# A change to a kernel

A Trainium2 kernel in Tile for eight cores. Each change is traced through the code before it is run; then its result is given, and at the end why.

## The reference

~~~python
import numpy as np
import jax
import jax.numpy as jnp
def _softmax(x, axis=-1):
    return jax.nn.softmax(x, axis=axis)
def _gelu(x):
    return jax.nn.gelu(x, approximate=True)
def _silu(x):
    return jax.nn.silu(x)
def _sigmoid(x):
    return jax.nn.sigmoid(x)
def _layernorm(x, axis=-1, eps=1e-05):
    m = jnp.mean(x, axis=axis, keepdims=True)
    v = jnp.var(x, axis=axis, keepdims=True)
    return (x - m) / jnp.sqrt(v + eps)
def _scatter_add(tgt, idx, src, axis=0):
    return tgt.at[idx].add(src)
def _segment_sum(src, seg, n):
    return jax.ops.segment_sum(src, seg, n)
kernel_name = 'mk_xattn_ffn_d1_seqx_r2_bac3b0'
def setup_float32(seed: int=0):
    np.random.seed(seed)
    _w = jnp.asarray
    def _rec_inputs():
        import jax
        import jax.numpy as jnp
        _rk = jax.random.key(0)
        x = -0.0002928 + 1 * jax.random.normal(jax.random.fold_in(_rk, 1), (8, 512, 512), jnp.float32)
        _lenS = 512 - jax.random.randint(jax.random.fold_in(_rk, 7), (8,), 0, max(1, 512 // 4) + 1, jnp.int32)
        _lenS2 = 512 - jax.random.randint(jax.random.fold_in(_rk, 8), (8,), 0, max(1, 512 // 4) + 1, jnp.int32)
        _ctx_1024P = jax.random.normal(jax.random.fold_in(_rk, 11), (8, 16, 512), jnp.float32)
        _ctx_1024c = jax.random.dirichlet(jax.random.fold_in(_rk, 511), 0.3 * jnp.ones((16,), jnp.float32), (8, 512))
        _ctx_1024t = jnp.einsum('bsk,bkd->bsd', _ctx_1024c, _ctx_1024P)
        _ctx_1024t = _ctx_1024t * jax.lax.rsqrt(jnp.mean(jnp.square(_ctx_1024t)) + 1e-12) * 0.953939
        ctx_1024 = -1.39393e-06 + 0.999914 * (_ctx_1024t + 0.3 * jax.random.normal(jax.random.fold_in(_rk, 611), (8, 512, 512), jnp.float32))
        return (x, ctx_1024)
    x, ctx_1024 = _rec_inputs()
    def _L0_xattn_setup():
        import jax, jax.numpy as jnp
        import numpy as np
        B, T, N_EMBD, N_HEAD = (2, 1024, 512, 16)
        HEAD = N_EMBD // N_HEAD
        WINDOW = 64
        key = jax.random.key(0)
        kq, kk, kv, kw = jax.random.split(key, 4)
        q = jax.random.normal(kq, (B, T, N_EMBD), dtype=jnp.float32)
        k = jax.random.normal(kk, (B, T, N_EMBD), dtype=jnp.float32)
        v = jax.random.normal(kv, (B, T, N_EMBD), dtype=jnp.float32)
        W_proj = jax.random.normal(kw, (N_EMBD, N_EMBD), dtype=jnp.float32) * (1.0 / np.sqrt(N_EMBD))
        b_proj = jnp.zeros((N_EMBD,), dtype=jnp.float32)
        return {'q': q, 'k': k, 'v': v, 'W_proj': W_proj, 'b_proj': b_proj}
    _L0_xattn_all = _L0_xattn_setup()
    _L0_xattn_in = {k: v for k, v in _L0_xattn_all.items() if k in ('W_proj', 'b_proj')}
    del _L0_xattn_all
    def _L0_ffn_setup():
        import jax, jax.numpy as jnp
        import numpy as np
        from jax import lax
        T, B, I, M, O = (128, 64, 512, 512, 512)
        def _xavier(key, shape):
            fan_out, fan_in = shape
            limit = float(np.sqrt(6.0 / (fan_in + fan_out)))
            return jax.random.uniform(key, shape, jnp.float32, -limit, limit)
        key = jax.random.key(0)
        ks = jax.random.split(key, 9)
        x = jax.random.normal(ks[0], (T, B, I), jnp.float32)
        return {'x': x, 'wf': _xavier(ks[1], (M, I)), 'uf': _xavier(ks[2], (M, M)), 'bf': jnp.zeros((M,), jnp.float32), 'wi': _xavier(ks[3], (M, I)), 'ui': _xavier(ks[4], (M, M)), 'bi': jnp.zeros((M,), jnp.float32), 'wc': _xavier(ks[5], (M, I)), 'uc': _xavier(ks[6], (M, M)), 'bc': jnp.zeros((M,), jnp.float32), 'wo': _xavier(ks[7], (O, I)), 'uo': _xavier(ks[8], (O, M)), 'bo': jnp.zeros((O,), jnp.float32), 'in_c': jnp.zeros((M,), jnp.float32)}
    _L0_ffn_all = _L0_ffn_setup()
    _L0_ffn_in = {k: v for k, v in _L0_ffn_all.items() if k in ('wf', 'uf', 'bf', 'wi', 'ui', 'bi', 'wc', 'uc', 'bc', 'wo', 'uo', 'bo', 'in_c')}
    del _L0_ffn_all
    return {'x': x, 'ctx_1024': ctx_1024, 'L0_xattn_W_proj': _L0_xattn_in['W_proj'], 'L0_xattn_b_proj': _L0_xattn_in['b_proj'], 'L0_ffn_wf': _L0_ffn_in['wf'], 'L0_ffn_uf': _L0_ffn_in['uf'], 'L0_ffn_bf': _L0_ffn_in['bf'], 'L0_ffn_wi': _L0_ffn_in['wi'], 'L0_ffn_ui': _L0_ffn_in['ui'], 'L0_ffn_bi': _L0_ffn_in['bi'], 'L0_ffn_wc': _L0_ffn_in['wc'], 'L0_ffn_uc': _L0_ffn_in['uc'], 'L0_ffn_bc': _L0_ffn_in['bc'], 'L0_ffn_wo': _L0_ffn_in['wo'], 'L0_ffn_uo': _L0_ffn_in['uo'], 'L0_ffn_bo': _L0_ffn_in['bo'], 'L0_ffn_in_c': _L0_ffn_in['in_c']}
def reference_float32(x, ctx_1024, L0_xattn_W_proj, L0_xattn_b_proj, L0_ffn_wf, L0_ffn_uf, L0_ffn_bf, L0_ffn_wi, L0_ffn_ui, L0_ffn_bi, L0_ffn_wc, L0_ffn_uc, L0_ffn_bc, L0_ffn_wo, L0_ffn_uo, L0_ffn_bo, L0_ffn_in_c):
    import jax
    import jax.numpy as jnp
    def _L0_xattn_ref(q, k, v, W_proj, b_proj):
        import jax, jax.numpy as jnp
        import numpy as np
        B, T, N_EMBD, N_HEAD = (2, 1024, 512, 16)
        HEAD = N_EMBD // N_HEAD
        WINDOW = 64
        Bsz, Tlen, _ = q.shape
        qh = q.reshape(Bsz, Tlen, N_HEAD, HEAD).transpose(0, 2, 1, 3)
        kh = k.reshape(Bsz, Tlen, N_HEAD, HEAD).transpose(0, 2, 1, 3)
        vh = v.reshape(Bsz, Tlen, N_HEAD, HEAD).transpose(0, 2, 1, 3)
        scale = 1.0 / np.sqrt(HEAD)
        scores = jnp.einsum('bhqd,bhkd->bhqk', qh, kh) * scale
        idx = jnp.arange(Tlen)
        dist = jnp.abs(idx[None, :] - idx[:, None])
        scores = jnp.where(dist[None, None] > WINDOW, -jnp.inf, scores)
        attn = jax.nn.softmax(scores, axis=-1)
        y = jnp.einsum('bhqk,bhkd->bhqd', attn, vh)
        y = y.transpose(0, 2, 1, 3).reshape(Bsz, Tlen, N_EMBD)
        return y @ W_proj.T + b_proj
    def _L0_ffn_ref(x, wf, uf, bf, wi, ui, bi, wc, uc, bc, wo, uo, bo, in_c):
        import jax, jax.numpy as jnp
        import numpy as np
        from jax import lax
        T, B, I, M, O = (128, 64, 512, 512, 512)
        def _xavier(key, shape):
            fan_out, fan_in = shape
            limit = float(np.sqrt(6.0 / (fan_in + fan_out)))
            return jax.random.uniform(key, shape, jnp.float32, -limit, limit)
        batch = x.shape[1]
        c0 = jnp.broadcast_to(in_c, (batch, in_c.shape[0]))
        def step(c, xt):
            ft = jax.nn.sigmoid(xt @ wf.T + c @ uf.T + bf)
            it = jax.nn.sigmoid(xt @ wi.T + c @ ui.T + bi)
            gt = jnp.tanh(xt @ wc.T + c @ uc.T + bc)
            c = ft * c + it * gt
            return (c, None)
        c_final, _ = lax.scan(step, c0, x)
        h = jnp.tanh(jnp.einsum('tbi,oi->tbo', x, wo) + c_final @ uo.T + bo)
        return h
    x = x + _L0_xattn_ref(_layernorm(x, axis=-1), ctx_1024, ctx_1024, L0_xattn_W_proj, L0_xattn_b_proj)
    x = x + _L0_ffn_ref(_layernorm(x, axis=-1), L0_ffn_wf, L0_ffn_uf, L0_ffn_bf, L0_ffn_wi, L0_ffn_ui, L0_ffn_bi, L0_ffn_wc, L0_ffn_uc, L0_ffn_bc, L0_ffn_wo, L0_ffn_uo, L0_ffn_bo, L0_ffn_in_c)
    return x
_drawn_inputs = setup_float32
def setup_float32(seed=0):
    import zlib
    import numpy as np
    out = dict(_drawn_inputs(seed))
    spreads = {'L0_xattn_b_proj': (0.0, 0.1),
     'L0_ffn_bf': (0.0, 0.8),
     'L0_ffn_bi': (0.0, 0.783),
     'L0_ffn_bc': (0.0, 0.1),
     'L0_ffn_bo': (0.0, 0.1),
     'L0_ffn_in_c': (0.0, 0.8)}
    factors = {}
    for name, (base, spread) in spreads.items():
        noise = np.random.default_rng([zlib.crc32(name.encode()), seed]).standard_normal(out[name].shape)
        drawn = base * np.exp(spread * noise) if base else spread * noise
        out[name] = jnp.asarray(drawn.astype(out[name].dtype))
    for name, factor in factors.items():
        out[name] = (out[name] * factor).astype(out[name].dtype)
    return out
def setup_inputs():
    return {k: jnp.asarray(v).astype(jnp.bfloat16) for k, v in setup_float32(0).items()}
def reference(**inputs):
    out = reference_float32(**{k: v.astype(jnp.float32) for k, v in inputs.items()})
    return jax.tree.map(lambda v: v.astype(jnp.bfloat16), out)
~~~

## The kernel

This version passes the check below.

~~~python
import concourse.bass as bass
from concourse import mybir
from concourse.expressions import smax, smin
from concourse.replica_groups import get_cc_xor_peer_info
BF = mybir.dt.bfloat16
F32 = mybir.dt.float32
AF = mybir.ActivationFunctionType
ALU = mybir.AluOpType
AX = mybir.AxisListType
NEG = -1.0e30
SC = 32 ** -0.5
def input_shard_spec():
    return {"x": (None, ("core_a", "core_b", "hbm"), None)}
def kernel(tc, ins, outs):
    nc = tc.nc
    out = outs[0]
    x_in, ctx = ins["x"], ins["ctx_1024"]
    from contextlib import ExitStack
    with ExitStack() as es:
        P1 = es.enter_context(tc.tile_pool(name="p1", bufs=1))
        W2 = es.enter_context(tc.tile_pool(name="w2", bufs=2))
        W4 = es.enter_context(tc.tile_pool(name="w4", bufs=4))
        PS = es.enter_context(tc.tile_pool(name="ps", bufs=1, space=bass.MemoryType.PSUM))
        def psum(tag, bufs):
            return PS.tile([128, 512], F32, name=tag, tag=tag, bufs=bufs)
        pid = nc.sync.partition_id()
        vpid = nc.vector.partition_id()
        gpid = nc.gpsimd.partition_id()
        wtok = smin(smax(pid - 1, 0), 5) * 64
        gtok = smin(smax(gpid - 1, 0), 5) * 64
        moff = 128 - (smin(vpid, 1) + smax(vpid - 6, 0)) * 64
        order = es.enter_context(ExitStack())
        order.enter_context(tc.manual_schedule(engines={
            mybir.EngineType.PE, mybir.EngineType.Activation, mybir.EngineType.DVE, mybir.EngineType.Pool,
            mybir.EngineType.SP}))
        xs = P1.tile([128, 4, 512], BF, name="xs")
        kT = [P1.tile([128, 4, 192], BF, name=f"kT{b}") for b in range(8)]
        QA = [P1.tile([128, 2, 4, 2, 128], BF, name=f"QA{i}") for i in range(2)]
        vA = P1.tile([128, 8, 512], BF, name="vA")
        vB = P1.tile([128, 8, 4, 128], BF, name="vB")
        bpb = P1.tile([128, 512], BF, name="bpb")
        wpn = P1.tile([128, 4, 512], BF, name="wpn")
        wpp = P1.tile([128, 4, 4, 4, 32], BF, name="wpp")
        wpT = P1.tile([128, 4, 512], BF, name="wpT")
        qx = P1.tile([128, 4, 512], BF, name="qx")
        xT2 = P1.tile([128, 4, 4, 128], BF, name="xT2")
        x1b = P1.tile([128, 4, 512], BF, name="x1b")
        mhalf = P1.tile([128, 1], F32, name="mhalf")
        ident = P1.tile([128, 128], BF, name="ident")
        mt = P1.tile([128, 320], BF, name="mt")
        msk = P1.tile([128, 2, 192], BF, name="msk")
        b3 = P1.tile([128, 12], BF, name="b3")
        c0 = P1.tile([128, 4], BF, name="c0")
        bb = P1.tile([128, 12, 64], BF, name="bb")
        sA = [P1.tile([128, 4, 64], BF, name=f"s{i}") for i in range(2)]
        bo1 = P1.tile([1, 512], BF, name="bo1")
        bo2 = P1.tile([1, 512], BF, name="bo2")
        ones1 = P1.tile([1, 128], BF, name="ones1")
        every = P1.tile([128, 4, 7, 512], BF, name="every")
        warm = P1.tile([128, 1], F32, name="warm")
        def pbf(tag):
            return PS.tile([128, 1024], BF, name=tag, tag=tag, bufs=1)
        xsrc = x_in.rearrange("(bp b2) s d -> (b2 s) bp d", b2=2)
        def load_kT(b):
            nc.sync.dma_start_transpose(out=kT[b][:], in_=ctx[b, bass.ds(wtok, 192), :])
        def load_vb(eng, tok, b):
            for ty in range(2):
                eng.dma_start(
                    out=vB[ty * 64:ty * 64 + 64, b, :, ty * 64:ty * 64 + 64],
                    in_=ctx[b, bass.ds(tok + 128, 64), :].rearrange("k (g t d) -> k g t d", g=4, t=2)[:, :, ty, :])
        WT = {}
        def load_w(n):
            t = P1.tile([128, 4, 512], BF, name="T" + n)
            nc.sync.dma_start_transpose(out=t[:], in_=ins["L0_ffn_" + n][:, :])
            WT[n] = t
        def load_va(b0):
            nc.sync.dma_start(out=vA[:, b0:b0 + 2, :],
                              in_=ctx[b0:b0 + 2, bass.ds(wtok, 128), :].rearrange("b k d -> k b d"))
        nc.scalar.dma_start(out=xs[:, 0:1, :], in_=xsrc[:, 0:1, :])
        load_kT(0)
        load_va(0)
        load_vb(nc.sync, wtok, 0)
        load_kT(1)
        load_vb(nc.sync, wtok, 1)
        nc.sync.dma_start(out=wpn[:], in_=ins["L0_xattn_W_proj"][:, :].rearrange("(c p) f -> p c f", p=128))
        load_kT(2)
        load_va(2)
        load_kT(3)
        nc.sync.dma_start(out=bpb[:], in_=ins["L0_xattn_b_proj"][:].partition_broadcast(128))
        for n in ("wf", "wi", "wc"):
            load_w(n)
        with nc.allow_non_contiguous_dma("tiny bias loads"):
            for i, n in enumerate(("bf", "bi", "bc")):
                nc.sync.dma_start(out=b3[:, 4 * i:4 * i + 4], in_=ins["L0_ffn_" + n][:].rearrange("(c p) -> p c", p=128))
            nc.sync.dma_start(out=c0[:], in_=ins["L0_ffn_in_c"][:].rearrange("(c p) -> p c", p=128))
        nc.sync.dma_start(out=bo1[:], in_=ins["L0_ffn_bo"][:].unsqueeze(0))
        load_kT(4)
        load_va(4)
        for n in ("uf", "ui", "uc"):
            load_w(n)
        load_kT(5)
        load_kT(6)
        load_va(6)
        load_kT(7)
        load_w("wo")
        load_w("uo")
        nc.vector.memset(warm[:], 0.0)
        nc.scalar.activation(warm[:], warm[:], AF.Exp)
        nc.scalar.dma_start(out=xs[:, 1:4, :], in_=xsrc[:, 1:4, :])
        nc.vector.memset(mhalf[:], -0.5)
        nc.vector.memset(ones1[:], 1.0)
        nc.vector.memset(QA[0][:], 0.0)
        nc.vector.memset(QA[1][:], 0.0)
        nc.gpsimd.memset(ident[:], 1.0)
        nc.gpsimd.affine_select(out=ident[:], in_=ident[:], pattern=[[1, 128]], compare_op=ALU.is_equal,
                                fill=0.0, base=0, channel_multiplier=-1)
        def make_mask():
            nc.gpsimd.memset(mt[:], 0.0)
            for p0 in (0, 64):
                v = mt[p0:p0 + 64, :]
                nc.gpsimd.affine_select(out=v, in_=v, pattern=[[1, 320]], compare_op=ALU.is_ge, fill=NEG,
                                        base=-64, channel_multiplier=-1)
                nc.gpsimd.affine_select(out=v, in_=v, pattern=[[-1, 320]], compare_op=ALU.is_ge, fill=NEG,
                                        base=192, channel_multiplier=1)
        def ln_stats(src, mul, tag):
            st = W2.tile([128, 6], F32, name="st", tag="st" + tag)
            nc.vector.bn_stats(st[:], src)
            mv = W2.tile([128, 2], F32, name="mv", tag="mv" + tag)
            nc.vector.bn_aggr(mv[:], st[:])
            r = W2.tile([128, 2], F32, name="r", tag="r" + tag)
            nc.vector.tensor_scalar(r[:, 1:2], mv[:, 1:2], 1e-5, mul, op0=ALU.add, op1=ALU.mult)
            nc.gpsimd.tensor_tensor(out=r[:, 0:1], in0=r[:, 1:2], in1=mhalf[:], op=ALU.pow)
            return mv, r
        def ln1_norm(bp, mv, r, eng):
            eng.tensor_scalar(qx[:, bp, :], xs[:, bp, :], mv[:, 0:1], r[:, 0:1], op0=ALU.subtract, op1=ALU.mult)
        def make_q(bp):
            mi = pbf("mi")
            for h in range(4):
                nc.tensor.transpose(mi[:, h * 128:h * 128 + 128], qx[:, bp, h * 128:h * 128 + 128], ident[:])
            qT = W2.tile([128, 4, 2, 64], BF, name="qT", tag="qT")
            qf = qT[:].rearrange("p h b q -> p (h b q)")
            if bp:
                nc.scalar.copy(qf, mi[:, 0:512])
            else:
                nc.vector.tensor_copy(qf, mi[:, 0:512])
            for j in range(4):
                rows = slice(32 * j, 32 * j + 32)
                dst = QA[bp % 2][rows, j // 2, :, :, (j % 2) * 64:(j % 2) * 64 + 64]
                (nc.gpsimd if bp else nc.vector).tensor_copy(dst, qT[rows])
        live = {}
        def scores(u):
            b, g = u // 4, u % 4
            qa, b2 = QA[(b // 2) % 2], b % 2
            S = psum("S", 2)[:, 0:384].rearrange("p (t k) -> p t k", t=2)
            nc.tensor.matmul(S[:, 0], lhsT=qa[:, 0, g, b2, :], rhs=kT[b][:, g, :], start=True, stop=True)
            nc.tensor.matmul(S[:, 1, 0:64], lhsT=qa[:, 1, g, b2, :], rhs=kT[b][:, g, 128:192], start=True, stop=True)
            nc.tensor.matmul(S[:, 1, 64:192], lhsT=qa[:, 1, g, b2, :], rhs=kT[b][:, g, 0:128], start=True, stop=True)
            live[u] = {"S": S}
        def maxes(u):
            S = live[u].pop("S")
            nm = W4.tile([128, 2], F32, name="nm", tag="nm")
            E = W4.tile([128, 2, 192], F32, name="E", tag="E")
            for ty in range(2):
                nc.vector.tensor_tensor_reduce(out=E[:, ty], in0=S[:, ty], in1=msk[:, ty], scale=-1.0, scalar=3.0e38,
                                               op0=ALU.add, op1=ALU.min, accum_out=nm[:, ty:ty + 1])
            live[u].update(E=E, nm=nm)
        sums = {}
        def exps(u):
            b, g = u // 4, u % 4
            if g == 0:
                sums[b] = W2.tile([128, 8], F32, name="sm", tag="sm")
            E, nm = live[u].pop("E"), live[u].pop("nm")
            Pt = W4.tile([128, 384], BF, name="Pt", tag="Pt")
            for ty in range(2):
                nc.scalar.activation(Pt[:, ty * 192:ty * 192 + 192], E[:, ty], AF.Exp, scale=-1.0, bias=nm[:, ty:ty + 1],
                                     accum_out=sums[b][:, 2 * g + ty:2 * g + ty + 1])
            live[u]["P"] = Pt
        def flips(u):
            Pt = live[u].pop("P")
            pt = pbf("pt")
            live[u]["pt"] = pt
            for ci in range(3):
                nc.tensor.transpose(pt[:, ci * 128:ci * 128 + 128], Pt[:, ci * 128:ci * 128 + 128], ident[:])
        def flip_out(u):
            pT = W4.tile([128, 384], BF, name="pT", tag="pT")
            if u % 4 == 1:
                nc.vector.tensor_copy(pT[:], live[u].pop("pt")[:, 0:384])
            else:
                nc.scalar.copy(pT[:], live[u].pop("pt")[:, 0:384])
            live[u]["pT"] = pT
        avs = {}
        def values(u):
            b, g = u // 4, u % 4
            if g == 0:
                avs[b] = psum("av", 2)
            pT = live[u].pop("pT")
            o = avs[b][:, g * 128:g * 128 + 128]
            nc.tensor.matmul(o, lhsT=pT[:, 128:256], rhs=vB[:, b, g, :], start=True, stop=False, skip_group_check=True)
            for ty in range(2):
                hp = 2 * g + ty
                nc.tensor.matmul(o[:, ty * 64:ty * 64 + 64], lhsT=pT[:, ty * 256:ty * 256 + 128],
                                 rhs=vA[:, b, hp * 64:hp * 64 + 64], start=False, stop=True, skip_group_check=True)
        Ys, yTs, x1s = {}, {}, {}
        def normalize(b):
            rc = W2.tile([128, 8], F32, name="rc", tag="rc")
            nc.vector.reciprocal(rc[:], sums.pop(b)[:])
            Y = W2.tile([128, 8, 32], BF, name="Y", tag="Y")
            avv = avs.pop(b)[:].rearrange("p (h t d) -> p h t d", h=8, t=2)
            for par in range(2):
                rows = slice(64 * par, 64 * par + 64)
                nc.vector.tensor_tensor(out=Y[rows], in0=avv[rows, :, par, :],
                                        in1=rc[rows].unsqueeze(2).broadcast_to([64, 8, 32]), op=ALU.mult)
            Ys[b] = Y
        def flip_y(b):
            Y, b2, bp = Ys.pop(b), b % 2, b // 2
            if b2 == 0:
                yTs[bp] = W2.tile([128, 4, 2, 64], BF, name="yT", tag="yT")
            mi_ps = pbf("mi")
            for j in range(2):
                nc.tensor.transpose(mi_ps[:, j * 128:j * 128 + 128],
                                    Y[:, 4 * j:4 * j + 4, :].rearrange("p h d -> p (h d)"), ident[:])
            nc.vector.tensor_copy(yTs[bp][:, :, b2, :], mi_ps[:, 0:256].rearrange("p (a q) -> p a q", q=64))
        xbs = {}
        def make_xb(bp):
            xb = W2.tile([128, 512], F32, name="xb", tag="xb")
            nc.gpsimd.tensor_tensor(out=xb[:], in0=xs[:, bp, :], in1=bpb[:], op=ALU.add)
            xbs[bp] = xb
        def proj(bp):
            yTp = yTs.pop(bp)
            pp = psum("av", 2)
            for jp in range(4):
                nc.tensor.matmul(pp[:], lhsT=yTp[:, jp].rearrange("p b q -> p (b q)"), rhs=wpT[:, jp, :],
                                 start=(jp == 0), stop=(jp == 3))
            x1 = W2.tile([128, 512], F32, name="x1", tag="x1")
            nc.vector.tensor_tensor(out=x1[:], in0=pp[:], in1=xbs.pop(bp)[:], op=ALU.add)
            mv, r = ln_stats(x1[:], 0.25, "b")
            xh = W2.tile([128, 512], BF, name="xh", tag="xh")
            nc.vector.tensor_scalar(xh[:], x1[:], mv[:, 0:1], r[:, 0:1], op0=ALU.subtract, op1=ALU.mult)
            nc.gpsimd.tensor_copy(x1b[:, bp, :], x1[:])
            x1s[bp] = xh
        def flip_x(bp):
            xh = x1s.pop(bp)
            mi_ps = pbf("mi")
            for k in range(4):
                nc.tensor.transpose(mi_ps[:, k * 128:k * 128 + 128], xh[:, k * 128:k * 128 + 128], ident[:])
            nc.scalar.copy(xT2[:, bp].rearrange("p k q -> p (k q)"), mi_ps[:, 0:512])
        def flip_wp(jp):
            mi_ps = pbf("mi")
            for c in range(4):
                nc.tensor.transpose(mi_ps[:, c * 128:c * 128 + 128], wpp[:, c, jp].rearrange("p h d -> p (h d)"), ident[:])
            nc.scalar.copy(wpT[:, jp, :], mi_ps[:, 0:512])
        fis, ggs = {}, {}
        bbf = bb[:].rearrange("p m q -> p (m q)")
        def open_fi(t):
            fis[t] = psum("fi", 1)
            nc.tensor.matmul(fis[t][:], lhsT=ident[:], rhs=bbf[:, 0:512], start=True, stop=False, skip_group_check=True)
        def open_g(t):
            ggs[t] = psum("gg", 1)[:, 0:256]
            nc.tensor.matmul(ggs[t], lhsT=ident[:], rhs=bbf[:, 512:768], start=True, stop=False, skip_group_check=True)
        def gate(n, dst, rhs_of, last):
            for m in range(4):
                for k in range(4):
                    nc.tensor.matmul(dst[:, m * 64:m * 64 + 64], lhsT=WT[n][:, k, m * 128:m * 128 + 128], rhs=rhs_of(k),
                                     start=False, stop=last and k == 3, skip_group_check=True)
        def of_x(t):
            return lambda k: xT2[:, t // 2, k, (t % 2) * 64:(t % 2) * 64 + 64]
        def of_s(t):
            return lambda k: sA[t % 2][:, k, :]
        acts = {}
        def tanh_fi(t):
            tfi = W2.tile([128, 512], BF, name="tfi", tag="tfi")
            nc.scalar.activation(tfi[:], fis.pop(t)[:], AF.Tanh, scale=0.25)
            a = W2.tile([128, 256], BF, name="a", tag="a")
            nc.vector.scalar_tensor_tensor(out=a[:], in0=tfi[:, 0:256], scalar=1.0,
                                           in1=sA[t % 2][:].rearrange("p k q -> p (k q)"), op0=ALU.add, op1=ALU.mult)
            acts[t] = (tfi, a)
        def tanh_g(t):
            tfi, a = acts.pop(t)
            tg = W2.tile([128, 256], BF, name="tg", tag="tg")
            nc.scalar.activation(tg[:], ggs.pop(t), AF.Tanh, scale=0.5)
            bq = W2.tile([128, 256], BF, name="bq", tag="bq")
            nc.vector.scalar_tensor_tensor(out=bq[:], in0=tfi[:, 256:512], scalar=1.0, in1=tg[:], op0=ALU.add, op1=ALU.mult)
            nc.vector.scalar_tensor_tensor(out=sA[(t + 1) % 2][:].rearrange("p k q -> p (k q)"), in0=a[:], scalar=0.5,
                                           in1=bq[:], op0=ALU.mult, op1=ALU.add)
        def w_fi(t):
            open_fi(t)
            gate("wf", fis[t][:, 0:256], of_x(t), False)
            gate("wi", fis[t][:, 256:512], of_x(t), False)
        def w_g(t):
            open_g(t)
            gate("wc", ggs[t], of_x(t), False)
        def u_fi(t):
            gate("uf", fis[t][:, 0:256], of_s(t), True)
            gate("ui", fis[t][:, 256:512], of_s(t), True)
        def u_g(t):
            gate("uc", ggs[t], of_s(t), True)
        lnr = {}
        lnr[0] = ln_stats(xs[:, 0, :], 32.0, "a")
        ln1_norm(0, *lnr[0], nc.vector)
        make_q(0)
        make_mask()
        nc.vector.tensor_copy(msk[:, 0, :], mt[:, bass.ds(moff, 192)])
        nc.vector.tensor_copy(msk[:, 1, 0:64], msk[:, 0, 128:192])
        nc.vector.tensor_copy(msk[:, 1, 64:192], msk[:, 0, 0:128])
        def const_vb(b0, nb):
            nc.gpsimd.memset(vB[0:64, b0:b0 + nb, :, 64:128], 0.0)
            nc.gpsimd.memset(vB[64:128, b0:b0 + nb, :, 0:64], 0.0)
        def use_bias():
            nc.vector.tensor_scalar(bb[:], b3[:].unsqueeze(2).broadcast_to([128, 12, 64]), 2.0, None, op0=ALU.mult)
            nc.vector.tensor_scalar(sA[0][:], c0[:].unsqueeze(2).broadcast_to([128, 4, 64]), 2.0, None, op0=ALU.mult)
            nc.vector.tensor_scalar(bo2[:], bo1[:], 2.0, None, op0=ALU.mult)
        def perm_wp(c):
            for j in range(2):
                nc.vector.tensor_copy(wpp[:, c, 2 * j:2 * j + 2],
                                      wpn[:, c, 256 * j:256 * j + 256].rearrange("p (h t d) -> p t h d", h=4, t=2))
        def load_v_rest():
            for b in range(2, 8):
                load_vb(nc.gpsimd, gtok, b)
        extra = {}
        def at(i, *f):
            extra.setdefault(i, []).extend(f)
        at(0, lambda: const_vb(0, 2))
        at(1, lambda: lnr.__setitem__(1, ln_stats(xs[:, 1, :], 32.0, "a")), lambda: ln1_norm(1, *lnr[1], nc.vector),
           lambda: const_vb(2, 6))
        at(2, lambda: make_q(1))
        at(4, lambda: load_v_rest())
        for c in range(4):
            at(4 + c, lambda c=c: perm_wp(c))
        for jp in range(4):
            at(8 + jp, lambda jp=jp: flip_wp(jp))
        at(8, lambda: make_xb(0))
        at(13, lambda: use_bias())
        for bp in range(4):
            o = 8 * bp
            if bp in (1, 2):
                at(o + 0, lambda bp=bp: lnr.__setitem__(bp + 1, ln_stats(xs[:, bp + 1, :], 32.0, "a")),
                   lambda bp=bp: ln1_norm(bp + 1, *lnr[bp + 1], nc.vector))
                at(o + 2, lambda bp=bp: make_q(bp + 1))
            if bp:
                at(o + 8, lambda bp=bp: make_xb(bp))
            at(o + 6, lambda bp=bp: normalize(2 * bp))
            at(o + 7, lambda bp=bp: flip_y(2 * bp))
            at(o + 10, lambda bp=bp: normalize(2 * bp + 1))
            at(o + 11, lambda bp=bp: flip_y(2 * bp + 1))
            at(o + 12, lambda bp=bp: proj(bp))
            if bp < 3:
                at(o + 14, lambda bp=bp: flip_x(bp))
                for j in range(2):
                    t, q = 2 * bp + j, o + 15 + 4 * j
                    at(q, lambda t=t: w_fi(t))
                    at(q + 1, lambda t=t: w_g(t))
                    at(q + 2, lambda t=t: u_fi(t), lambda t=t: tanh_fi(t))
                    at(q + 3, lambda t=t: u_g(t), lambda t=t: tanh_g(t))
        last = max(extra) + 1
        for i in range(last):
            if i < 32:
                scores(i)
            if 0 <= i - 3 < 32:
                values(i - 3)
            if 0 <= i - 2 < 32:
                flips(i - 2)
            if 0 <= i - 1 < 32:
                exps(i - 1)
            if i < 32:
                maxes(i)
            if 0 <= i - 2 < 32:
                flip_out(i - 2)
            for f in extra.get(i, []):
                f()
        flip_x(3)
        w_fi(6)
        w_g(6)
        u_fi(6)
        tanh_fi(6)
        u_g(6)
        tanh_g(6)
        w_fi(7)
        w_g(7)
        nc.vector.tensor_copy(every[0:1, 0, 0, 0:64], sA[1][0:1, 0, :])
        u_fi(7)
        tanh_fi(7)
        u_g(7)
        tanh_g(7)
        order.close()
        s = sA[0]
        sd = P1.tile([128, 4, 2, 64], BF, name="sd")
        nc.vector.tensor_copy(sd[:, :, 0, :], s[:])
        nc.scalar.copy(sd[:, :, 1, :], s[:])
        mine = [P1.tile([128, 512], BF, name=f"mine{i}") for i in range(4)]
        for bp in range(4):
            z = PS.tile([128, 512], F32, name="z", tag=("S", "S", "av", "av")[bp], bufs=2)
            nc.tensor.matmul(z[:], lhsT=ones1[:], rhs=bo2[:], start=True, stop=False)
            for k in range(4):
                nc.tensor.matmul(z[:], lhsT=xT2[:, bp, k, :], rhs=WT["wo"][:, k, :], start=False, stop=False)
            for k in range(4):
                nc.tensor.matmul(z[:], lhsT=sd[:, k].rearrange("p b q -> p (b q)"), rhs=WT["uo"][:, k, :],
                                 start=False, stop=(k == 3))
            h = W2.tile([128, 512], BF, name="h", tag="h")
            nc.scalar.activation(h[:], z[:], AF.Tanh, scale=0.5)
            nc.vector.tensor_tensor(out=mine[bp][:], in0=h[:], in1=x1b[:, bp, :], op=ALU.add)
        with tc.collective(replica_groups=[list(range(8))], shared_outs=[every[:]], sems=4) as cc:
            for arm in tc.SwitchCoreId([mybir.EngineType.Pool], n=256):
                rank = arm.logical % 8
                if rank == 0:
                    cc.wait_entry_barrier(synchronizes=[every[:]])
                    for bp in range(4):
                        inc = 0
                        for r in range(1, 8):
                            info = get_cc_xor_peer_info(arm.logical ^ r, r, node_id_4=arm.node_id_4)
                            inc += bin(info.peer_dma_mask).count("1")
                        cc.wait_inc(cc.sems[bp], inc, acquire=[every[:, bp]])
                else:
                    info = get_cc_xor_peer_info(arm.logical, rank, node_id_4=arm.node_id_4)
                    for bp in range(4):
                        cc.remote_dma(every[:, bp, rank - 1, :], mine[bp][:], remote_sem=cc.sems[bp],
                                      pid=info.peer_pid, routing_id=info.peer_routing_id,
                                      dma_engine_mask=info.peer_dma_mask)
        first = pid == 0
        for bp in range(4):
            for b2 in range(2):
                rows = slice(b2 * 64, b2 * 64 + 64)
                nc.sync.dma_start(out=out[2 * bp + b2, 0:64, :], in_=mine[bp][rows, :], cond=first)
                nc.sync.dma_start(out=out[2 * bp + b2, 64:512, :].rearrange("(r s) d -> s r d", r=7),
                                  in_=every[rows, bp], cond=first)
~~~

## The check

Each version is built for the chip and then run in the instruction-level simulator with its race detector on. The run must end, and the outputs must be finite and agree with the reference within bounds. A version can fail by a data race, a semaphore race, a deadlock, NaN or inf, wrong values, a read of memory that it has not written, or a refusal by the build. The simulator fills memory that was never written with NaN and refuses most reads of bytes that still belong to an earlier tile. Tile gives a tile its slot at its first write; tiles of one tag take their slots in the order in which the code first writes them, while other ready work may be reordered; a deadlock over slots is found when the kernel is built.

## Change 1, to the kernel above

~~~diff
--- before.py
+++ after.py
@@ -114,29 +114,31 @@
         nc.gpsimd.memset(ident[:], 1.0)
         nc.gpsimd.affine_select(out=ident[:], in_=ident[:], pattern=[[1, 128]], compare_op=ALU.is_equal,
                                 fill=0.0, base=0, channel_multiplier=-1)
-        def make_mask():
-            nc.gpsimd.memset(mt[:], 0.0)
-            for p0 in (0, 64):
-                v = mt[p0:p0 + 64, :]
-                nc.gpsimd.affine_select(out=v, in_=v, pattern=[[1, 320]], compare_op=ALU.is_ge, fill=NEG,
-                                        base=-64, channel_multiplier=-1)
-                nc.gpsimd.affine_select(out=v, in_=v, pattern=[[-1, 320]], compare_op=ALU.is_ge, fill=NEG,
-                                        base=192, channel_multiplier=1)
+        nc.gpsimd.memset(mt[:], 0.0)
+        for p0 in (0, 64):
+            v = mt[p0:p0 + 64, :]
+            nc.gpsimd.affine_select(out=v, in_=v, pattern=[[1, 320]], compare_op=ALU.is_ge, fill=NEG,
+                                    base=-64, channel_multiplier=-1)
+            nc.gpsimd.affine_select(out=v, in_=v, pattern=[[-1, 320]], compare_op=ALU.is_ge, fill=NEG,
+                                    base=192, channel_multiplier=1)
         def ln_stats(src, mul, tag):
-            st = W2.tile([128, 6], F32, name="st", tag="st" + tag)
+            st = W2.tile([128, 6], F32, name="st", tag="st" + tag, bufs=4)
             nc.vector.bn_stats(st[:], src)
-            mv = W2.tile([128, 2], F32, name="mv", tag="mv" + tag)
+            mv = W2.tile([128, 2], F32, name="mv", tag="mv" + tag, bufs=4)
             nc.vector.bn_aggr(mv[:], st[:])
-            r = W2.tile([128, 2], F32, name="r", tag="r" + tag)
+            r = W2.tile([128, 2], F32, name="r", tag="r" + tag, bufs=4)
             nc.vector.tensor_scalar(r[:, 1:2], mv[:, 1:2], 1e-5, mul, op0=ALU.add, op1=ALU.mult)
             nc.gpsimd.tensor_tensor(out=r[:, 0:1], in0=r[:, 1:2], in1=mhalf[:], op=ALU.pow)
             return mv, r
         def ln1_norm(bp, mv, r, eng):
             eng.tensor_scalar(qx[:, bp, :], xs[:, bp, :], mv[:, 0:1], r[:, 0:1], op0=ALU.subtract, op1=ALU.mult)
-        def make_q(bp):
-            mi = pbf("mi")
+        mis = {}
+        def q_flip(bp):
+            mi = mis["q"] = pbf("mi")
             for h in range(4):
                 nc.tensor.transpose(mi[:, h * 128:h * 128 + 128], qx[:, bp, h * 128:h * 128 + 128], ident[:])
+        def q_out(bp):
+            mi = mis.pop("q")
             qT = W2.tile([128, 4, 2, 64], BF, name="qT", tag="qT")
             qf = qT[:].rearrange("p h b q -> p (h b q)")
             if bp:
@@ -212,13 +214,16 @@
                                         in1=rc[rows].unsqueeze(2).broadcast_to([64, 8, 32]), op=ALU.mult)
             Ys[b] = Y
         def flip_y(b):
-            Y, b2, bp = Ys.pop(b), b % 2, b // 2
-            if b2 == 0:
-                yTs[bp] = W2.tile([128, 4, 2, 64], BF, name="yT", tag="yT")
-            mi_ps = pbf("mi")
+            Y = Ys.pop(b)
+            mi_ps = mis["y"] = pbf("mi")
             for j in range(2):
                 nc.tensor.transpose(mi_ps[:, j * 128:j * 128 + 128],
                                     Y[:, 4 * j:4 * j + 4, :].rearrange("p h d -> p (h d)"), ident[:])
+        def y_out(b):
+            b2, bp = b % 2, b // 2
+            mi_ps = mis.pop("y")
+            if b2 == 0:
+                yTs[bp] = W2.tile([128, 4, 2, 64], BF, name="yT", tag="yT")
             nc.vector.tensor_copy(yTs[bp][:, :, b2, :], mi_ps[:, 0:256].rearrange("p (a q) -> p a q", q=64))
         xbs = {}
         def make_xb(bp):
@@ -231,24 +236,31 @@
             for jp in range(4):
                 nc.tensor.matmul(pp[:], lhsT=yTp[:, jp].rearrange("p b q -> p (b q)"), rhs=wpT[:, jp, :],
                                  start=(jp == 0), stop=(jp == 3))
+            x1s[bp] = pp
+        def residual(bp):
+            pp = x1s.pop(bp)
             x1 = W2.tile([128, 512], F32, name="x1", tag="x1")
             nc.vector.tensor_tensor(out=x1[:], in0=pp[:], in1=xbs.pop(bp)[:], op=ALU.add)
-            mv, r = ln_stats(x1[:], 0.25, "b")
+            x1s[bp] = (x1,) + ln_stats(x1[:], 0.25, "b")
+            nc.gpsimd.tensor_copy(x1b[:, bp, :], x1[:])
+        def ln2_norm(bp):
+            x1, mv, r = x1s.pop(bp)
             xh = W2.tile([128, 512], BF, name="xh", tag="xh")
             nc.vector.tensor_scalar(xh[:], x1[:], mv[:, 0:1], r[:, 0:1], op0=ALU.subtract, op1=ALU.mult)
-            nc.gpsimd.tensor_copy(x1b[:, bp, :], x1[:])
             x1s[bp] = xh
         def flip_x(bp):
             xh = x1s.pop(bp)
-            mi_ps = pbf("mi")
+            mi_ps = mis["x"] = pbf("mi")
             for k in range(4):
                 nc.tensor.transpose(mi_ps[:, k * 128:k * 128 + 128], xh[:, k * 128:k * 128 + 128], ident[:])
-            nc.scalar.copy(xT2[:, bp].rearrange("p k q -> p (k q)"), mi_ps[:, 0:512])
+        def x_out(bp):
+            nc.scalar.copy(xT2[:, bp].rearrange("p k q -> p (k q)"), mis.pop("x")[:, 0:512])
         def flip_wp(jp):
-            mi_ps = pbf("mi")
+            mi_ps = mis["w"] = pbf("mi")
             for c in range(4):
                 nc.tensor.transpose(mi_ps[:, c * 128:c * 128 + 128], wpp[:, c, jp].rearrange("p h d -> p (h d)"), ident[:])
-            nc.scalar.copy(wpT[:, jp, :], mi_ps[:, 0:512])
+        def wp_out(jp):
+            nc.scalar.copy(wpT[:, jp, :], mis.pop("w")[:, 0:512])
         fis, ggs = {}, {}
         bbf = bb[:].rearrange("p m q -> p (m q)")
         def open_fi(t):
@@ -270,14 +282,18 @@
         def tanh_fi(t):
             tfi = W2.tile([128, 512], BF, name="tfi", tag="tfi")
             nc.scalar.activation(tfi[:], fis.pop(t)[:], AF.Tanh, scale=0.25)
+            acts[t] = tfi
+        def forget(t):
             a = W2.tile([128, 256], BF, name="a", tag="a")
-            nc.vector.scalar_tensor_tensor(out=a[:], in0=tfi[:, 0:256], scalar=1.0,
+            nc.vector.scalar_tensor_tensor(out=a[:], in0=acts[t][:, 0:256], scalar=1.0,
                                            in1=sA[t % 2][:].rearrange("p k q -> p (k q)"), op0=ALU.add, op1=ALU.mult)
-            acts[t] = (tfi, a)
+            acts[t] = (acts[t], a)
         def tanh_g(t):
-            tfi, a = acts.pop(t)
             tg = W2.tile([128, 256], BF, name="tg", tag="tg")
             nc.scalar.activation(tg[:], ggs.pop(t), AF.Tanh, scale=0.5)
+            acts[t] += (tg,)
+        def update(t):
+            tfi, a, tg = acts.pop(t)
             bq = W2.tile([128, 256], BF, name="bq", tag="bq")
             nc.vector.scalar_tensor_tensor(out=bq[:], in0=tfi[:, 256:512], scalar=1.0, in1=tg[:], op0=ALU.add, op1=ALU.mult)
             nc.vector.scalar_tensor_tensor(out=sA[(t + 1) % 2][:].rearrange("p k q -> p (k q)"), in0=a[:], scalar=0.5,
@@ -295,10 +311,15 @@
         def u_g(t):
             gate("uc", ggs[t], of_s(t), True)
         lnr = {}
-        lnr[0] = ln_stats(xs[:, 0, :], 32.0, "a")
-        ln1_norm(0, *lnr[0], nc.vector)
-        make_q(0)
-        make_mask()
+        def ln1_stats(bp):
+            lnr[bp] = ln_stats(xs[:, bp, :], 32.0, "a")
+        def ln1_out(bp):
+            ln1_norm(bp, *lnr[bp], nc.vector)
+        ln1_stats(0)
+        ln1_out(0)
+        q_flip(0)
+        ln1_stats(1)
+        q_out(0)
         nc.vector.tensor_copy(msk[:, 0, :], mt[:, bass.ds(moff, 192)])
         nc.vector.tensor_copy(msk[:, 1, 0:64], msk[:, 0, 128:192])
         nc.vector.tensor_copy(msk[:, 1, 64:192], msk[:, 0, 0:128])
@@ -316,71 +337,75 @@
         def load_v_rest():
             for b in range(2, 8):
                 load_vb(nc.gpsimd, gtok, b)
-        extra = {}
-        def at(i, *f):
-            extra.setdefault(i, []).extend(f)
-        at(0, lambda: const_vb(0, 2))
-        at(1, lambda: lnr.__setitem__(1, ln_stats(xs[:, 1, :], 32.0, "a")), lambda: ln1_norm(1, *lnr[1], nc.vector),
-           lambda: const_vb(2, 6))
-        at(2, lambda: make_q(1))
-        at(4, lambda: load_v_rest())
+        plan = {}
+        def at(i, where, f, *args):
+            plan.setdefault((i, where), []).append((f, args))
+        def run(i, where):
+            for f, args in plan.get((i, where), []):
+                f(*args)
+        at(0, "pool", const_vb, 0, 2)
+        at(0, "dve1", ln1_stats, 2)
+        at(1, "dve1", ln1_stats, 3)
+        at(1, "dve1", ln1_out, 1)
+        at(2, "pe1", q_flip, 1)
+        at(2, "act1", q_out, 1)
+        at(2, "pool", const_vb, 2, 6)
+        at(2, "dve1", ln1_out, 2)
+        at(3, "dve1", ln1_out, 3)
+        at(3, "pool", load_v_rest)
         for c in range(4):
-            at(4 + c, lambda c=c: perm_wp(c))
+            at(4 + c // 2, "dve1", perm_wp, c)
         for jp in range(4):
-            at(8 + jp, lambda jp=jp: flip_wp(jp))
-        at(8, lambda: make_xb(0))
-        at(13, lambda: use_bias())
+            at((5, 6, 8, 9)[jp], "pe1", flip_wp, jp)
+            at((5, 6, 8, 9)[jp], "act1", wp_out, jp)
+        at(12, "dve1", use_bias)
         for bp in range(4):
             o = 8 * bp
             if bp in (1, 2):
-                at(o + 0, lambda bp=bp: lnr.__setitem__(bp + 1, ln_stats(xs[:, bp + 1, :], 32.0, "a")),
-                   lambda bp=bp: ln1_norm(bp + 1, *lnr[bp + 1], nc.vector))
-                at(o + 2, lambda bp=bp: make_q(bp + 1))
-            if bp:
-                at(o + 8, lambda bp=bp: make_xb(bp))
-            at(o + 6, lambda bp=bp: normalize(2 * bp))
-            at(o + 7, lambda bp=bp: flip_y(2 * bp))
-            at(o + 10, lambda bp=bp: normalize(2 * bp + 1))
-            at(o + 11, lambda bp=bp: flip_y(2 * bp + 1))
-            at(o + 12, lambda bp=bp: proj(bp))
-            if bp < 3:
-                at(o + 14, lambda bp=bp: flip_x(bp))
-                for j in range(2):
-                    t, q = 2 * bp + j, o + 15 + 4 * j
-                    at(q, lambda t=t: w_fi(t))
-                    at(q + 1, lambda t=t: w_g(t))
-                    at(q + 2, lambda t=t: u_fi(t), lambda t=t: tanh_fi(t))
-                    at(q + 3, lambda t=t: u_g(t), lambda t=t: tanh_g(t))
-        last = max(extra) + 1
-        for i in range(last):
+                at(o + 2, "pe1", q_flip, bp + 1)
+                at(o + 2, "act1", q_out, bp + 1)
+            at(o + 7, "pool", make_xb, bp)
+            for b in (2 * bp, 2 * bp + 1):
+                at(4 * b + 6, "dve1", normalize, b)
+                at(4 * b + 7, "pe1", flip_y, b)
+                at(4 * b + 7, "dve1", y_out, b)
+            at(o + 12, "pe1", proj, bp)
+            at(o + 13, "dve0", residual, bp)
+            at(o + 14, "dve0", ln2_norm, bp)
+            at(o + 14, "pe2", flip_x, bp)
+            at(o + 14, "act1", x_out, bp)
+            for j in range(2):
+                t, q = 2 * bp + j, o + 15 + 4 * j
+                at(q, "pe1", w_fi, t)
+                at(q + 1, "pe1", w_g, t)
+                at(q + 2, "pe1", u_fi, t)
+                at(q + 3, "pe1", u_g, t)
+                at(q + 3, "act0", tanh_fi, t)
+                at(q + 3, "dve1", forget, t)
+                at(q + 4, "act0", tanh_g, t)
+                at(q + 4, "dve1", update, t)
+        at(43, "dve2", lambda: nc.vector.tensor_copy(every[0:1, 0, 0, 0:64], sA[1][0:1, 0, :]))
+        for i in range(48):
             if i < 32:
                 scores(i)
             if 0 <= i - 3 < 32:
                 values(i - 3)
             if 0 <= i - 2 < 32:
                 flips(i - 2)
+            run(i, "act0")
+            run(i, "pe1")
             if 0 <= i - 1 < 32:
                 exps(i - 1)
+            run(i, "dve0")
+            run(i, "pe2")
             if i < 32:
                 maxes(i)
             if 0 <= i - 2 < 32:
                 flip_out(i - 2)
-            for f in extra.get(i, []):
-                f()
-        flip_x(3)
-        w_fi(6)
-        w_g(6)
-        u_fi(6)
-        tanh_fi(6)
-        u_g(6)
-        tanh_g(6)
-        w_fi(7)
-        w_g(7)
-        nc.vector.tensor_copy(every[0:1, 0, 0, 0:64], sA[1][0:1, 0, :])
-        u_fi(7)
-        tanh_fi(7)
-        u_g(7)
-        tanh_g(7)
+            run(i, "act1")
+            run(i, "dve1")
+            run(i, "dve2")
+            run(i, "pool")
         order.close()
         s = sA[0]
         sd = P1.tile([128, 4, 2, 64], BF, name="sd")
@@ -417,8 +442,9 @@
                                       dma_engine_mask=info.peer_dma_mask)
         first = pid == 0
         for bp in range(4):
+            nc.sync.dma_start(out=out[2 * bp:2 * bp + 2, 0:64, :], in_=mine[bp][:], cond=first)
+        for bp in range(4):
             for b2 in range(2):
                 rows = slice(b2 * 64, b2 * 64 + 64)
-                nc.sync.dma_start(out=out[2 * bp + b2, 0:64, :], in_=mine[bp][rows, :], cond=first)
                 nc.sync.dma_start(out=out[2 * bp + b2, 64:512, :].rearrange("(r s) d -> s r d", r=7),
                                   in_=every[rows, bp], cond=first)
~~~

### Trace

1. The diff in order.
 - `make_mask` becomes inline Pool code on `mt`.
 - The `st`, `mv` and `r` tags get bufs=4.
 - `make_q` splits into `q_flip`/`q_out`. `flip_y`, `flip_x` and `flip_wp` also split, into a PE half and a copy half, with the `mi` bank handed over through `mis`.
 - `proj` splits into `proj`, `residual` and `ln2_norm`, on tags `av`, `x1` and `xh`.
 - `tanh_fi`/`tanh_g` split off `forget` and `update`, on `sA`, `a`, `tg` and `bq`.
 - The prologue moves `ln1_stats(1)` ahead of `q_out(0)`.
 - `extra` becomes `plan` with named places, and the loop runs 48 trips. `perm_wp`, `flip_wp` and `use_bias` get new trips.
 - The epilogue stores `mine[bp]` in one DMA per `bp`.

2. Inline mask. Is `mt` complete before `msk` reads it? The memset and four `affine_select` lines come before the `tensor_copy(msk[:, 0, :], mt[...])` line in the code, so Tile sees a read after a write and inserts the wait. Pool is a legal engine for SBUF. This closes.

3. Statistics slots. Tag "a" is first written for bp 0 in the prologue, 1 before `q_out(0)`, 2 on trip 0 and 3 on trip 1. Four slots hold four tiles, so none is reused while `ln1_out` still needs one. `ln1_out` runs in the prologue and on trips 1, 2 and 3, each after its statistics. The growth is a few dozen bytes per partition.

4. The `mi` bank, bufs=1. Its users by trip are: prologue q; 2 q; 5 and 6 wp; 7 y; 8 and 9 wp; 10 q; 11 y; 14 x; 15 y; 18 q; 19 y; and so on to 35 y and 38 x. No trip holds two users. Each copy half sits in the same trip as its PE half, later in code order (`act1` or `dve1`). Neither copy waits on a later PE instruction, so no cycle forms over this slot.

5. QA reuse. `q_out(2)` on trip 10 writes `QA[0]`. Its old readers are `scores(0..7)` and its new ones start at `scores(16)`. `q_out(3)` on trip 18 writes `QA[1]`, whose old readers are `scores(8..15)` and whose new ones start at 24. `q_out(1)` on trip 2 precedes `scores(8)`. This closes by the trip numbers.

6. Weight permutation against its flips. After `scores`, `values` and `flips`, the trip order is `act0`, `pe1`, `exps`, `dve0`, `pe2`, `maxes`, `flip_out`, `act1`, `dve1`, `dve2`, `pool`.
 - `at(4 + c // 2, "dve1", perm_wp, c)` puts c=0 and 1 on trip 4, and c=2 and 3 on trip 5.
 - `at((5, 6, 8, 9)[jp], "pe1", flip_wp, jp)` puts jp=0 on trip 5.
 - Does `flip_wp(0)` need all c? Its loop is `for c in range(4)` with input `wpp[:, c, jp]`, so it reads `wpp[:, 0..3, 0]`.
 - `perm_wp(c)` writes `wpp[:, c, 0:2]` and `wpp[:, c, 2:4]`, only for its own c.
 - On trip 5, `run(i, "pe1")` stands before `run(i, "dve1")`. The transposes for c=2 and c=3 are therefore recorded before any write of `wpp[:, 2]` or `wpp[:, 3]`.

7. Could anything order that the other way? Tile derives dependencies from the traced order, so the later `tensor_copy` becomes a write after the read and waits for the transpose. `manual_schedule` covers PE and DVE, so the printed order stays. `wpp` is filled nowhere else: only `wpn` is loaded by DMA, and no memset touches `wpp`. Before the change, `perm_wp(3)` was on trip 7 and the first flip on trip 8. Now `flip_wp(0)` reads two quarters of its input unwritten on every schedule. For jp=1 on trip 6 all four are written.

8. Consequence. The unwritten bytes hold the simulator's NaN fill. They go through the transpose into columns 256 to 511 of `mi`, then into `wpT[:, 0, :]`, which `proj` uses at jp=0 for every `bp`. The read itself is the first event; NaN in the result follows from it.

9. The `av` slots, bufs=2. First writes are av0 on trip 3, av1 on 7, av2 on 11, proj0 on 12, av3 on 15. Releases are `normalize(0)` on 6, `normalize(1)` on 10, `residual(0)` on 13 and `normalize(2)` on 14. Each new tile finds a slot freed on an earlier trip. `make_xb(bp)` on trip o+7 precedes `residual` on o+13.

10. Recurrence. For t=0, q=15: `u_fi` on 17; `tanh_fi` and `forget` on 18; `u_g` on 18; `tanh_g` and `update` on 19. `w_fi(1)` on 19 follows `tanh_fi(0)`, which frees `fi`. `w_g(1)` on 20 follows `tanh_g(0)`. `u_fi(1)` on 21 reads `sA[1]` after `update(0)`. For t=7, q=43 and `update(7)` lands on 47, the last trip of `range(48)`. `use_bias` on 12 precedes `open_fi` on 15. The `every` poke on 43 is in `dve2`, after `update(6)` in `dve1`.

11. The store `out[2 * bp:2 * bp + 2, 0:64, :]` has shape 2 × 64 × 512 against `mine[bp]`, 128 × 512. Element count and order agree: partition 64·b2+s goes to batch b2, row s. Whether the builder accepts the unequal shapes is not settled by the printed lines; a refusal stays possible.

12. Weighing. The read in step 6 is certain on every schedule and nothing in the code closes it. The store shape is only a possible refusal. The forecast is a failure by a read of `wpp` bytes that were never written, with NaN in the projection as its later effect.

Verdict before the run: it reads memory that it has not written, or goes out of bounds (chance of passing: 3 in 100).

### Result

The version produced NaN or inf.

~~~text
concourse.bass_interp.WorkerFailure: Worker process crashed during simulation: 1 (exit code 1), 2 (exit code 1), 3 (exit code 1), 4 (exit code 1), 5 (exit code 1), 6 (exit code 1), 7 (exit code 1), 8 (exit code 1)
Worker 1 raised bass_rust.NonfiniteError: mi_376 has 32768 nan elements, 50%
(The other workers' errors are in this exception's `raised`, and on stderr.)
~~~

## Trying a fix

Step 6 found this fault. In `mi_376`, 32768 NaN elements are 128 × 256, half of the 128 × 512 that `flip_wp(0)` fills: the blocks of c=2 and c=3. Both `perm_wp` calls must precede trip 5's `pe1`.

~~~diff
--- before.py
+++ after.py
@@ -355,5 +355,5 @@
         at(3, "pool", load_v_rest)
         for c in range(4):
-            at(4 + c // 2, "dve1", perm_wp, c)
+            at(3 + c // 2, "dve1", perm_wp, c)
         for jp in range(4):
             at((5, 6, 8, 9)[jp], "pe1", flip_wp, jp)
~~~

The permutations now fall on trips 3 and 4, so all of `wpp` is written in code order before `flip_wp(0)` on trip 5, and Tile makes the transposes wait. The `wpn` load is issued before the loop and waits for nothing on DVE, so no cycle appears. No tile or slot count changes. The `mi`, `av` and recurrence trips recount cleanly. The run reached simulation, so the build did not refuse the reshaped store; a hidden value or race fault is the remaining risk. Chance of passing: 92 in 100.

The patched version passed the check.

The run confirms that finishing all four `perm_wp` calls on trip 4 is enough, and that the build and the check accept the rest of the change, the reshaped `mine[bp]` store included; the patched version was not run on a chip. The patch cures the fault. It gives up only the trip placement of the copies: each `perm_wp` runs one trip earlier, two of them beside `ln1_out(3)`. The code shows no other place to mend.

## Why change 1 failed

The deciding rule is stated in the check above: never-written memory is NaN. Tile does not move a write ahead of a read that the code traces first; it makes the write wait. Before the change, `perm_wp(3)` on trip 7 and `flip_wp(0)` on trip 8 put the last copy one trip before the first flip, so place order within a trip did not matter.

The code shows harm on a chip too (not run). The transposes precede the writes in the recorded order, so stale SBUF bytes would enter `wpT[:, 0, :]`, and `proj` uses that slice for every `bp`. The result would then depend on whatever those bytes held.

The trace in hindsight. Step 6 decided it, with the correct trips and place order; the cause was reached.

Step 8 traces the NaN into columns 256 to 511 of `mi` correctly. Step 12 and the verdict forecast the wrong visible form, since they name an unwritten read as the failure and leave the NaN to the projection. Step 12 says "NaN in the projection as its later effect", but the run stopped at NaN in `mi`, before any projection; the message reports those elements and no refused read.

Step 3's "a few dozen bytes" is false. `st`, `mv` and `r` take 24 + 8 + 8 = 40 bytes, and two more slots for each of the suffixes `a` and `b` add 160 bytes per partition before padding.

Step 11's open doubt about the store shapes is settled for the build and simulator: the patched version keeps that store and passed.

To carry over. When work is rescheduled into named places within a trip, compare each consumer's whole input range with its producers by trip and by place order. Here a transpose reading all four c shared a trip with the copies that wrote the last two.
